# A change to a kernel

A Trainium2 kernel in raw Bass. Each change is traced through the code before it is run; then its result is given, and at the end why.

## The inputs

The reference program's inputs, by name, type and shape:

~~~text
L0_attn_x: float32 [2, 1024, 128]
L0_attn_w_qkv: float32 [128, 384]
L0_attn_w_out: float32 [128, 128]
L0_attn_head_scales: float32 [8]
L0_ffn_norm1_w: float32 [128]
L0_ffn_norm2_w: float32 [128]
L0_ffn_Wq: float32 [128, 128]
L0_ffn_Wdkv: float32 [64, 128]
L0_ffn_Wuk: float32 [128, 64]
L0_ffn_Wuv: float32 [128, 64]
L0_ffn_Wo: float32 [128, 128]
L0_ffn_ln_g: float32 [64]
L0_ffn_ln_b: float32 [64]
L0_ffn_gate_w: float32 [4, 128]
L0_ffn_gate_b: float32 [4]
L0_ffn_W1: float32 [4, 512, 128]
L0_ffn_b1: float32 [4, 512]
L0_ffn_W2: float32 [4, 128, 512]
L0_ffn_b2: float32 [4, 128]
~~~

## The kernel

This version passes the check below. Parts that the changes do not touch are left out, as marked.

~~~python
from contextlib import ExitStack
import numpy as np
import concourse.bass as bass
from concourse import mybir
F32 = mybir.dt.float32
BF16 = mybir.dt.bfloat16
I32 = mybir.dt.int32
ALU = mybir.AluOpType
ACT = mybir.ActivationFunctionType
AX_X = mybir.AxisListType.X
P = 128
B, T, C = 2, 1024, 128
NT = B * T // P
TB = T // P
NB = B * T // 512
HG = 4
VW = 32
E, HID = 4, 512
HC = HID // P
LAT = 64
SLOTS = 3
VSLOTS = 2
PSLOTS = 4
PARTS = 3
NEG = -1.0e30
class Attention:
    def __init__(self, n, hd, products, scale):
        self.n, self.hd, self.products, self.scale = n, hd, products, scale
        self.heads = C // hd
        self.gb = self.heads // HG
        self.groups = B * self.gb
        self.gw = HG * hd
        self.kprod = len(products) * hd
ATT = [Attention(0, 16, [(0, 0), (0, 1), (1, 0), (1, 1), (0, 2), (2, 0)], 16 ** -0.5),
       Attention(1, 8, [(0, 0), (0, 1), (1, 0), (1, 1), (0, 2), (2, 0), (1, 2), (2, 1)], 8 ** -0.5)]
KMAX = 96
KEXP = KMAX + 3
GROUPS = [(at, g) for at in ATT for g in range(at.groups)]
NF = len(GROUPS)
def exp_steps():
    out = []
    for qb in range(T // 512):
        for j in [*range(4 * qb, 4 * qb + 4), *range(4 * qb)]:
            lo = max(0, (j - 4 * qb) * P)
            out.append((qb, j, lo, 512 - lo, j >= 4 * qb))
    return out
STEPS = exp_steps()
NS = len(STEPS)
END = [max(s for s in range(NS) if STEPS[s][0] == qb) for qb in range(T // 512)]
def exp_units():
    out = []
    for s, (_, _, _, n, _) in enumerate(STEPS):
        nh = min(HG, 512 // n)
        out += [(s, h, nh) for h in range(0, HG, nh)]
    return out
UNITS = exp_units()
NU = len(UNITS)
LAST_UNIT = [max(v for v in range(NU) if UNITS[v][0] == s) for s in range(NS)]
MASKED = [s for s in range(NS) if STEPS[s][4]]
NM = len(MASKED)
def max_units():
    out = []
    for i in range(TB):
        for c in range(i // 4 + 1):
            w = min(512, (i + 1) * P - 512 * c)
            nh = min(HG, 512 // w)
            out += [(i, c, h, nh, w) for h in range(0, HG, nh)]
    return out
MAXES = max_units()
NX = len(MAXES)
assert NX % 2 == 0 and NS % PSLOTS == 0
LAG = 2
SCB, SCN = 0, 2
SIDE = [2, 3]
PVB = 4
MAXB, MAXN = 5, 3
def split_block(M):
    return M // 8, M // 4 % 2, M // 2 % 2, M % 2
def backbone():
    out = []
    for u in range(NX):
        out.append((-1 + u / (NX + 6), ("max", 0, u)))
    out += [(-0.1, ("combine", 0)), (-0.09, ("turnmax", 0)), (-0.08, ("rows", 0))]
    taken = [NX] + [0] * NF
    later = []
    total = HG * sum(st[3] for st in STEPS)
    for F in range(NF + 1):
        passed = 0
        def add(step, w=0):
            nonlocal passed
            pos = F + passed / total
            out.append((pos, step))
            passed += w
            for e in later:
                e[0] -= 1
            while later and later[0][0] <= 0:
                out.append((pos, later.pop(0)[1]))
            for G in range(F + 1, min(F + 3, NF)):
                lo, hi = MAX_LATE if G == ATT[0].groups else (max(MAX_SPREAD[0], 1 - G), MAX_SPREAD[1])
                while taken[G - 1] == NX and taken[G] < min(NX, int(NX * (F + passed / total - (G - 1) - lo) / (hi - lo))):
                    out.append((pos, ("max", G, taken[G])))
                    taken[G] += 1
                    if taken[G] == NX:
                        out.append((pos, ("combine", G)))
                        for wait, what in ((2, "turnmax"), (2, "rows")):
                            later.append([wait, (what, G)])
                        later.sort(key=lambda e: e[0])
        def product(s):
            if s >= LAG or F:
                G, r = (F, s - LAG) if s >= LAG else (F - 1, s - LAG + NS)
                add(("pv", G, r))
                if r in END:
                    q = END.index(r)
                    for wait, what in ((1, "evac"), (3, "turn")):
                        later.append([wait, (what, G, q)])
                    later.sort(key=lambda e: e[0])
        for s in range(NS if F < NF else LAG):
            units = [v for v in range(NU) if UNITS[v][0] == s] if F < NF else []
            for v in units:
                add(("scores", F, v), UNITS[v][2] * STEPS[s][3])
                if v == units[min(1, len(units) - 1)]:
                    product(s)
            if not units:
                product(s)
            elif STEPS[s][4]:
                out.append((out[-1][0], ("mask", F, s)))
    out += [(NF + 0.5, e[1]) for e in later]
    return out
MAX_SPREAD = (-0.2, 0.78)
MAX_LATE = (0.4, 0.9)
def before_first(b):
    out = [("feed", "x", b, 0), ("feat", "x", b, 0), ("feed", "x", b, 1), ("feat", "x", b, 1)]
    M0 = 4 * b
    for m in range(M0, M0 + 5):
        if m < M0 + 4:
            out.append(("proj", m, 0))
        if m > M0:
            out.append(("mid", m - 1))
        if m < M0 + 4:
            out.append(("hi", m))
        if m > M0:
            out += [("lo", m - 1), ("store", m - 1)]
            if m - 1 == 1:
                out.append(("load", 0, 0))
        if m < M0 + 4:
            out.append(("r1", m))
    for i in range(2):
        out += [("v_proj", 0, b, i), ("v_out", 0, b, i)]
    return out
def root(of, b, blocks):
    return [("root", of, b, blocks, part) for part in range(4)]
def rms(n, b, blocks):
    out = [("square", n, b, i) for i in blocks] + [("square_sum", n, b, i) for i in blocks]
    out += root(f"rms{n}", b, blocks) + [("hat", n, b, i) for i in blocks]
    for i in blocks:
        if n:
            out.append(("x12", b, i))
        out += [("feed", f"hat{n}", b, i), ("feat", f"hat{n}", b, i)]
    return out
def output(n, b, blocks):
    out = []
    for i in blocks:
        out += [("feed", f"att{n}", b, i), ("feat", f"att{n}", b, i)]
    for i in blocks:
        out += [("y", n, b, i), ("residual", n, b, i)]
    return out
def both(kind, *args):
    return [(kind, *args, i) for i in range(2)]
def between(b):
    out = output(0, b, (0, 1))
    out += both("moments", 0, b) + root("x1", b, (0, 1)) + both("layer_norm", 0, b)
    out += rms(0, b, (0, 1))
    M0 = 8 + 4 * b
    tail = {}
    def block(m):
        rest = tail.pop(m - 1, [])
        own = [("proj", m, 0), ("rotate", m, 0), ("proj", m, 1), ("rotate", m, 1), ("rotated", m)]
        tail[m] = [("hi", m), ("r1", m), ("mid", m), ("lo", m), ("store", m)]
        mixed = []
        for k in range(5):
            mixed.append(own[k])
            mixed += rest[k:k + 1]
        return mixed + ([("load", ATT[0].groups, 0)] if m == 10 else [])
    out += [("latent", b, 0), ("lat_copy", b, 0), ("latent", b, 1), ("lat_copy", b, 1)]
    q0 = block(M0)
    roots = root("latent", b, (0, 1))
    out += q0[:1] + [("lat_moments", b, 0)] + q0[1:3] + [("lat_moments", b, 1)] + q0[3:4] + roots[:2] + q0[4:] + roots[2:]
    q1 = block(M0 + 1)
    out += q1[:3] + both("lat_norm", b) + q1[3:]
    for i in range(2):
        out += [("lat_turn", b, i), ("lat_feat", b, i)]
    out += block(M0 + 2) + block(M0 + 3)
    v = []
    for i in range(2):
        v += [("v_proj", 1, b, i), ("v_out", 1, b, i)]
    last = tail.pop(M0 + 3)
    for k in range(5):
        out += [last[k]] + v[k:k + 1]
    return out
def ready(b, blocks):
    out = output(1, b, blocks) + rms(1, b, blocks)
    for i in blocks:
        out += [("gate", b, i), ("pick", b, i)]
    return out
def experts(b, i):
    out = []
    for c in range(E * HC + 2):
        if c < E * HC:
            out += [("hidden", b, i, c), ("relu", b, i, c)]
        if c % HC == 1 and c > HC:
            e = c // HC - 1
            out += [("expert", b, i, e, t) for t in range(4)] + [("pick_up", b, i, e)]
    return out + [("moments", 2, b, i)] + root("result", b, (i,)) + [("layer_norm", 2, b, i), ("out", b, i)]
READER = {"feed": "feat", "y": "residual", "latent": "lat_copy", "lat_turn": "lat_feat", "v_proj": "v_out",
          "gate": "pick", "hidden": "relu", "expert": "pick_up"}
LONG = {"layer_norm": 1.5, "hat": 2.0, "lat_norm": 2.0, "moments": 1.5, "pick": 1.5}
def spread(steps, first, last):
    total, passed, out = sum(LONG.get(s[0], 1.0) for s in steps), 0, []
    for s in steps:
        out.append((first + (last - first) * passed / total, s))
        passed += LONG.get(s[0], 1.0)
    return out
def loads(position, F):
    return [(position, ("load", F, k)) for k in range(2)]
def schedule():
    out = backbone()
    out += spread(before_first(0), -3, -2) + loads(-2, 0)[1:]
    out += spread(before_first(1), -1.5, -0.5) + [(-1.0, ("copy_v", 0)), *loads(-0.45, 1)]
    out += loads(0.02, 2) + loads(1.02, 3)
    out += [(0.05, ("weights",)), (0.7, ("partners",)), (0.6, ("b2_parts",))]
    out += [(-1.005 + 0.7 * F, ("pads", F)) for F in range(SLOTS)]
    out += spread(between(0), *BETWEEN[0]) + loads(BETWEEN[0][1], 4)[1:] + loads(BETWEEN[0][1], 5)
    out += spread(between(1), *BETWEEN[1])
    for F in range(6, NF):
        out += loads(F - 2 + 0.02, F)
    out += [(F - 1 + 0.4, ("copy_v", F)) for F in range(1, NF)]
    out += [(F - 2 + 0.1, ("zeros", F)) for F in range(ATT[0].groups, ATT[0].groups + SLOTS)]
    out += spread(ready(0, (0, 1)) + experts(0, 0) + experts(0, 1), *AFTER)
    out += spread(ready(1, (0,)), *LAST) + [(12.9, ("quiet",))]
    out += spread(experts(1, 0), 13, 14) + spread(ready(1, (1,)), 13, 13.7) + spread(experts(1, 1), 14, 15)
    return [s for _, s in sorted(out, key=lambda e: e[0])]
BETWEEN = [(2.21, 3.12), (4.21, 5.95)]
AFTER = (8.21, 11.7)
LAST = (11.71, 12.4)
SCHEDULE = schedule()
def plan():
    nth, bank_of, freed_by, turn_of = {}, {}, {}, {}
    seen, reader = {}, {}
    banks, nth_use = list(range(8)), {}
    for s in SCHEDULE:
        kind = s[0]
        seen[kind] = seen.get(kind, 0) + 1
        assert s not in nth
        nth[s] = seen[kind]
        if s == ("load", 0, 1):
            banks = [0, 1] + SIDE
        elif s == ("load", 2, 0):
            banks = SIDE
        elif kind == "quiet":
            banks = list(range(8))
        if kind == "expert" and s[4]:
            bank_of[s] = bank_of[s[:4] + (0,)]
        elif kind in READER or kind == "proj":
            bank = min((b for b in banks if b not in reader or reader[b] in nth), key=lambda b: nth_use.get(b, -1))
            nth_use[bank] = len(nth)
            bank_of[s] = bank
            if bank in reader:
                freed_by[s] = reader[bank]
            if kind == "proj":
                reader[bank] = ("r1", s[1]) if s[1] < 8 else ("rotate", s[1], s[2])
            else:
                reader[bank] = (READER[kind],) + s[1:4]
        if kind == "feed" and s[1][:3] == "att":
            assert ("turn", ATT[0].groups * int(s[1][3]) + ATT[int(s[1][3])].gb * (s[2] + 1) - 1, s[3]) in nth, s
        if kind in ("max", "turn", "turnmax"):
            turn_of[s] = len(turn_of) + 1
    return nth, bank_of, freed_by, turn_of
NTH, BANK_OF, FREED_BY, TURN_OF = plan()
STEP_KINDS = sorted({s[0] for s in SCHEDULE})
def nth(*step):
    return NTH[step]
def build(nc, a, out):
    ctx = ExitStack()
    with ctx:
        def sb(name, shape, dt=F32):
            return ctx.enter_context(nc.sbuf_tensor(name, shape, dt))
        def sem(name):
            return ctx.enter_context(nc.semaphore(name))
        ps = ctx.enter_context(nc.psum_tensor("ps", [P, 8, 512], F32))
        ident = sb("ident", [P, P])
# ... lines 291 to 319 left out
        feat = sb("feat", [P, B * T])
# ... lines 321 to 331 left out
        latT = work[0:LAT, 3072:4096]
        b2, b2r = rope[0:1, 0, :], rope[0:1, 1, :]
        b2s = parts[0:1, 2, :, :]
        qs = sb("qs", [P, SLOTS, HG, T], BF16)
        ks = sb("ks", [P, SLOTS, HG, T], BF16)
        vs = sb("vs", [P, VSLOTS, TB, HG * VW])
        pr = sb("pr", [P, PSLOTS, HG, 512])
        ot = sb("ot", [P, 2, 512])
        rc = sb("rc", [P, 2, 4, HG])
        mparts = sb("mparts", [P, SLOTS, HG, TB, 2])
        nmax = sb("nmax", [P, SLOTS, HG * TB])
        nrow = sb("nrow", [HG * TB, 2, P])
        nparts = sb("nparts", [HG * TB, SLOTS, 3, P], BF16)
        logit = sb("logit", [P, NT, E])
        lmax = sb("lmax", [P, NT])
        eq = sb("eq", [P, NT, E])
        onehot = sb("onehot", [P, NT, E])
        used = sb("used", [P, 2, NT])
        scr = [[nc.dram_tensor(f"scr{n}{k}", [3, B, C, T], BF16, kind="Internal").ap() for k in "qk"]
               for n in range(2)]
        done = {k: sem("done_" + k) for k in STEP_KINDS if k not in (
            "scores", "max", "store", "load", "rows", "out", "quiet", "weights", "turn", "turnmax",
            "b2_parts", "combine")}
# ... lines 355 to 361 left out
        given, taken = sem("given"), sem("taken")
        combined = sem("combined")
        ns_hi, ns_mid, np_ready = sem("ns_hi"), sem("ns_mid"), sem("np_ready")
        rc_done = sem("rc_done")
        stored = [sem(f"stored{i}") for i in range(PARTS)]
        qk_in = [sem(f"qk_in{i}") for i in range(SLOTS)]
        rows_in, out_done = sem("rows_in"), sem("out_done")
        block = ctx.enter_context(nc.Block())
        def loaded(F):
            return sum(32 * len(GROUPS[G][0].products) for G in range(F % SLOTS, F + 1, SLOTS))
        def stored_value(M):
            return 16 * (M // PARTS + 1)
        def scores_at(F, v):
            s, _, nh = UNITS[v]
            bank = ps[:, SCB + (F * NU + v) % SCN, 0:nh * STEPS[s][3]]
            return bank.rearrange("p (h n) -> p h n", h=nh)
        def turn_bank(*step):
            return ps[:, MAXB + TURN_OF[step] % MAXN, :]
        def maxes_at(F, u):
            _, _, _, nh, w = MAXES[u]
            return turn_bank("max", F, u)[:, 0:nh * w].rearrange("p (h w) -> p h w", h=nh)
        def by_group(at, b):
            return vall[:, b * T:(b + 1) * T].rearrange("p (g i w) -> p g i w", g=at.gb, i=TB)
        def side(*step):
            return ps[:, BANK_OF[step], :]
        def tiles(t, b, i):
            return t[:, block_tiles(b, i), :]
        def block_tiles(b, i):
            return slice(TB * b + 4 * i, TB * b + 4 * i + 4)
        def columns(b, i):
            return slice(b * T + i * 512, b * T + i * 512 + 512)
        @block.sync
        def _(sp):
# ... lines 395 to 401 left out
            def weights():
                for dst, src in [(w_out[:, :], "w_out"), (wq2[:, 0, :], "WqT"), (wdkv[:, :], "WdkvT"),
                                 (wuk[:, 0, :], "WukT"), (wuv[:, :], "WuvT"), (wo[:, :], "WoT"),
                                 (norm_w[:, 0:1], "norm1"), (norm_w[:, 1:2], "norm2"),
                                 (ln_gb[:, 0:1], "ln_g"), (ln_gb[:, 1:2], "ln_b"),
                                 (gate_w[:, :], "gateT"), (gate_b[:, :], "gate_b")]:
                    sp.dma_start(dst, a[src]).then_inc(w_in, 16)
                sp.dma_start(b2, a["b2"]).then_inc(b2_in, 16)
                sp.dma_start(cos[:, :], a["cos"]).then_inc(cs_in, 16)
                sp.dma_start(sin[:, :], a["sin"]).then_inc(cs_in, 16)
                for dst, src in [(w1[:, :], "W1T"), (w2[:, :, :], "W2T"), (b1[:, :], "b1T")]:
                    sp.dma_start(dst, a[src]).then_inc(moe_in, 16)
            def move_b2():
                sp.wait_ge(b2_split, 3)
                for p in range(3):
                    sp.dma_start(b2p[p:p + 1, :], b2s[:, p, :]).then_inc(b2_moved, 16)
            def store(M):
                n, b, k, i = split_block(M)
                sp.wait_ge(done["lo"], nth("lo", M))
                dst = scr[n][k][:, b, :, i * 512:(i + 1) * 512]
                sp.dma_start(dst.rearrange("a c t -> c a t"), parts[:, M % PARTS, :, :]).then_inc(stored[M % PARTS], 16)
            def load(F, k):
                at, g = GROUPS[F]
                first = 8 * at.n + 4 * (g // at.gb) + 2 * k
                for M in range(first, first + 2):
                    sp.wait_ge(stored[M % PARTS], stored_value(M))
                if F >= SLOTS:
                    sp.wait_ge(scored, (F - SLOTS + 1) * NU)
                for j, pair in enumerate(at.products):
                    src = scr[at.n][k][pair[k]].rearrange("b c t -> (b c) t")[g * at.gw:(g + 1) * at.gw, :]
                    sp.dma_start((qs, ks)[k][j * at.hd:(j + 1) * at.hd, F % SLOTS, :, :],
                                 src.rearrange("(h d) t -> d h t", d=at.hd)).then_inc(qk_in[F % SLOTS], 16)
            def rows(F):
                sp.wait_ge(np_ready, F + 1)
                for p in range(3):
                    sp.dma_start(qs[KMAX + p:KMAX + p + 1, F % SLOTS, :, :].rearrange("a h t -> a (h t)"),
                                 nparts[:, F % SLOTS, p, :]).then_inc(rows_in, 16)
            o_view = out.rearrange("b (t p) c -> p (b t) c", p=P)
            for kind, *args in SCHEDULE:
                if kind == "store":
# ... lines 442 to 456 left out
        def _(pool):
# ... lines 458 to 475 left out
            def pads(slot):
                pool.wait_ge(*before)
                pool.memset(ks[KMAX:KEXP, slot, :, :], 1.0).then_inc(done["pads"], 1)
                pool.wait_ge(done["pads"], nth("pads", slot))
            def zeros(F):
                pool.wait_ge(scored, (F - SLOTS + 1) * NU)
                pool.wait_ge(*before)
                pool.memset(qs[ATT[1].kprod:KMAX, F % SLOTS, :, :], 0.0).then_inc(done["zeros"], 1)
                pool.wait_ge(done["zeros"], nth("zeros", F))
            def copy_v(F):
                at, g = GROUPS[F]
                b = g // at.gb
                pool.wait_ge(done["v_out"], nth("v_out", at.n, b, 1))
                if F >= VSLOTS:
                    pool.wait_ge(done["pv"], nth("pv", F - VSLOTS, NS - 1))
                dst = vs[:, F % VSLOTS, :, :].rearrange("p t (h v) -> p t h v", v=VW)[:, :, :, 1:1 + at.hd]
                src = by_group(at, b)[:, g % at.gb, :, :].rearrange("p i (h d) -> p i h d", h=HG)
                pool.tensor_copy(dst, src).then_inc(done["copy_v"], 1)
            def mask(F, s):
                p = pr[:, s % PSLOTS, :, 0:P]
                pool.wait_ge(exped, nth("scores", F, LAST_UNIT[s]))
                pool.affine_select(out=p, in_=p, compare_op=ALU.is_ge, fill=0.0, base=0,
                                   pattern=[[0, HG], [1, P]], channel_multiplier=-1).then_inc(done["mask"], 1)
            for step in SCHEDULE:
# ... lines 500 to 508 left out
                elif kind == "rotated":
                    M, = args
# ... lines 511 to 514 left out
                elif kind == "r1" and args[0] >= 8:
                    M, = args
# ... lines 517 to 520 left out
                elif kind == "lo" and args[0] >= 4:
                    M, = args
# ... lines 523 to 543 left out
        def _(pe):
            def wait_bank(*step):
                if step in FREED_BY:
                    reader = FREED_BY[step]
                    pe.wait_ge(done[reader[0]], nth(*reader))
            def maxima(F, u):
                i, c, h0, nh, w = MAXES[u]
                bank = maxes_at(F, u)
                if F == 0 and u == 0:
                    pe.wait_ge(done["r1"], nth("r1", 3))
                    pe.wait_ge(done["v_out"], nth("v_out", 0, 0, 1))
                    pe.wait_ge(made, 7)
                if u == 0:
                    pe.wait_ge(qk_in[F % SLOTS], loaded(F))
                    if ("zeros", F) in NTH:
                        pe.wait_ge(done["zeros"], nth("zeros", F))
                if TURN_OF["max", F, u] > MAXN:
                    pe.wait_ge(taken, TURN_OF["max", F, u] - MAXN)
                diagonal = 512 * c + w == (i + 1) * P
                if diagonal:
                    pe.matmul(bank[:, :, w - P:w], identb[:, :], cmask[:, 0:nh, :], start=True, stop=False,
                              skip_group_check=True)
                for h in range(nh):
                    last = pe.matmul(bank[:, h, :], qs[0:KMAX, F % SLOTS, h0 + h, i * P:(i + 1) * P],
                                     ks[0:KMAX, F % SLOTS, h0 + h, 512 * c:512 * c + w],
                                     start=not diagonal, stop=True, skip_group_check=True)
                last.then_inc(given, 1)
            def scores(F, v):
                st, h0, nh = UNITS[v]
                qb, j, lo, n, _ = STEPS[st]
                if F == 0 and v == 0:
                    pe.wait_ge(done["r1"], nth("r1", 7))
                    pe.wait_ge(done["v_out"], nth("v_out", 0, 1, 1))
                if v == 0:
                    pe.wait_ge(rows_in, 48 * (F + 1))
                    if ("pads", F) in NTH:
                        pe.wait_ge(done["pads"], nth("pads", F))
                if F or v >= SCN:
                    pe.wait_ge(exped, nth("scores", F, v) - SCN)
                to = scores_at(F, v)
                for h in range(nh):
                    last = pe.matmul(to[:, h, :], ks[0:KEXP, F % SLOTS, h0 + h, j * P:(j + 1) * P],
                                     qs[0:KEXP, F % SLOTS, h0 + h, qb * 512 + lo:qb * 512 + lo + n],
                                     start=True, stop=True)
                last.then_inc(scored, 1)
            def weigh(F, st):
                qb, j, lo, n, diagonal = STEPS[st]
                if st == 0:
                    pe.wait_ge(done["copy_v"], nth("copy_v", F))
                if j == 4 * qb and (F or qb):
                    pe.wait_ge(done["evac"], nth("evac", F, qb) - 1)
                pe.wait_ge(exped, nth("scores", F, LAST_UNIT[st]))
                if diagonal:
                    pe.wait_ge(done["mask"], nth("mask", F, st))
                for h in range(HG):
                    last = pe.matmul(ps[VW * h:VW * (h + 1), PVB, lo:lo + n],
                                     vs[:, F % VSLOTS, j, VW * h:VW * (h + 1)], pr[:, st % PSLOTS, h, 0:n],
                                     start=(j == 4 * qb), stop=(st == END[qb]), skip_group_check=True)
                last.then_inc(done["pv"], 1)
            def turn(F, q):
                pe.wait_ge(done["evac"], nth("evac", F, q))
                pe.wait_ge(taken, TURN_OF["turn", F, q] - MAXN)
                bank = turn_bank("turn", F, q)
                for t in range(4):
                    last = pe.transpose(bank[:, t * P:(t + 1) * P], ot[:, q, t * P:(t + 1) * P], ident[:, :])
                last.then_inc(given, 1)
            def turn_max(F):
                pe.wait_ge(combined, F + 1)
                pe.wait_ge(taken, TURN_OF["turnmax", F] - MAXN)
                pe.transpose(turn_bank("turnmax", F)[0:HG * TB, 0:P], nmax[:, F % SLOTS, :], ident[:, :]).then_inc(given, 1)
            def feed(src, b, i):
                if src == "x":
                    pe.wait_ge(x_in[2 * b + i], 16)
                    tile = [x0[:, TB * b + 4 * i + t, :] for t in range(4)]
                elif src[:3] == "att":
                    at = ATT[int(src[3])]
                    F = GROUPS.index((at, at.gb * (b + 1) - 1))
                    pe.wait_ge(taken, TURN_OF["turn", F, i])
                    tile = [att[:, 4 * i + t, b * C:(b + 1) * C] for t in range(4)]
                else:
                    pe.wait_ge(done["hat"], nth("hat", int(src[3]), b, i))
                    tile = [xn[:, TB * b + 4 * i + t, :] for t in range(4)]
                wait_bank("feed", src, b, i)
                bank = side("feed", src, b, i)
                for t in range(4):
                    last = pe.transpose(bank[:, t * P:(t + 1) * P], tile[t], ident[:, :])
                last.then_inc(done["feed"], 1)
# ... lines 631 to 646 left out
            def by_tiles(step, src, weight, width=C):
                wait_bank(*step)
                for t in range(4):
                    last = pe.matmul(side(*step)[:, t * width:(t + 1) * width], src[:, t * P:(t + 1) * P], weight,
                                     start=True, stop=True)
                last.then_inc(done[step[0]], 1)
            def expert(b, i, e, t):
                to = side("expert", b, i, e, t)[:, t * P:(t + 1) * P]
                wait_bank("expert", b, i, e, t)
                pe.wait_ge(done["relu"], nth("relu", b, i, e * HC + HC - 1))
                pe.matmul(to, ones3[0:3, :], b2p[0:3, e * C:(e + 1) * C], start=True, stop=False, skip_group_check=True)
                for c in range(HC):
                    last = pe.matmul(to, hid[:, e % 2, c, t * P:(t + 1) * P], w2[:, e * HC + c, :],
                                     start=False, stop=(c == HC - 1), skip_group_check=True)
                last.then_inc(done["expert"], 1)
# ... lines 662 to 722 left out
        def _(act):
            for step in SCHEDULE:
# ... lines 725 to 746 left out
                elif kind == "hi":
                    M, = args
# ... lines 749 to 757 left out
                elif kind == "mid":
                    M, = args
                    act.wait_ge(done["r1"], nth("r1", M))
                    act.copy(parts[:, M % PARTS, 1, :], rest[:, M % 2, :]).then_inc(done["mid"], 1)
                elif kind == "v_out":
# ... lines 763 to 765 left out
                    if n == 1:
                        F = ATT[0].gb * (b + 1) - 1
# ... lines 768 to 799 left out
        def _(dve):
            linked = [0]
            def link(ins):
                linked[0] += 1
                ins.then_inc(dchain, 1)
                dve.wait_ge(dchain, linked[0])
            def combine(F):
                dve.wait_ge(taken, TURN_OF["max", F, NX - 1])
                dve.tensor_reduce(nmax[:, F % SLOTS, :], mparts[:, F % SLOTS, :, :, :].rearrange("p h i c -> p (h i) c"),
                                  AX_X, ALU.max, negate=True).then_inc(combined, 1)
            def split_max(F):
                index = TURN_OF["turnmax", F]
                src, np = turn_bank("turnmax", F)[0:HG * TB, 0:P], nparts[:, F % SLOTS, :, :]
                dve.wait_ge(given, index)
                dve.tensor_copy(np[:, 0, :], src).then_inc(ns_hi, 1)
                dve.wait_ge(ns_hi, F + 1)
                dve.tensor_tensor(nrow[:, 0, :], src, np[:, 0, :], ALU.subtract).then_inc(taken, 1)
                dve.wait_ge(taken, index)
                dve.tensor_copy(np[:, 1, :], nrow[:, 0, :]).then_inc(ns_mid, 1)
                dve.wait_ge(ns_mid, F + 1)
                dve.tensor_tensor(np[:, 2, :], nrow[:, 0, :], np[:, 1, :], ALU.subtract).then_inc(np_ready, 1)
            def normalise(F, q):
                at, g = GROUPS[F]
                src = turn_bank("turn", F, q).rearrange("p (t h v) -> p t h v", t=4, h=HG)
                dve.wait_ge(given, TURN_OF["turn", F, q])
                dve.reciprocal(rc[:, q, :, :], src[:, :, :, 0]).then_inc(rc_done, 1)
                dve.wait_ge(rc_done, 2 * F + q + 1)
                dst = att[:, 4 * q:4 * q + 4, g * at.gw:(g + 1) * at.gw].rearrange("p i (h d) -> p i h d", h=HG)
                w = rc[:, q, :, :].unsqueeze(3).broadcast_to([P, 4, HG, at.hd])
                dve.tensor_tensor(dst, src[:, :, :, 1:1 + at.hd], w, ALU.mult).then_inc(taken, 1)
            def moments(src, tiles):
                for t in tiles:
                    last = dve.bn_stats(stats[:, t, :], src(t))
                link(last)
                for t in tiles:
                    last = dve.bn_aggr(mv[:, t, :], stats[:, t, :])
                return last
# ... lines 837 to 857 left out
            def b2_parts():
                dve.wait_ge(b2_in, 16)
                dve.wait_ge(stored[2], stored_value(5))
                dve.tensor_copy(b2s[:, 0, :], b2).then_inc(b2_split, 1)
                dve.wait_ge(b2_split, 1)
                link(dve.tensor_tensor(b2r, b2, b2s[:, 0, :], ALU.subtract))
                dve.tensor_copy(b2s[:, 1, :], b2r).then_inc(b2_split, 1)
                dve.wait_ge(b2_split, 2)
                dve.tensor_tensor(b2s[:, 2, :], b2r, b2s[:, 1, :], ALU.subtract).then_inc(b2_split, 1)
            def partners():
                dve.wait_ge(w_in, 16 * 12)
                half = ATT[1].hd // 2
                for w in (wq2, wuk):
                    own = w[:, 0, :].rearrange("p (h d) -> p h d", d=2 * half)
                    pair = w[:, 1, :].rearrange("p (h d) -> p h d", d=2 * half)
                    link(dve.tensor_scalar(pair[:, :, 0:half], own[:, :, half:2 * half], -1.0, None, ALU.mult))
                    link(dve.tensor_copy(pair[:, :, half:2 * half], own[:, :, 0:half]))
                dve.engine_nop().then_inc(done["partners"], 1)
# ... lines 876 to 900 left out
            for step in SCHEDULE:
# ... lines 902 to 920 left out
                elif kind == "r1" and args[0] < 8:
                    M, = args
# ... lines 923 to 927 left out
                elif kind == "lo" and args[0] < 4:
                    M, = args
# ... lines 930 to 1001 left out
OUT = ((B, T, C), "float32")
def shape_constants():
    half = ATT[1].hd // 2
    inv = (np.float32(1.0) / np.power(np.float32(10000.0), np.arange(half, dtype=np.float32) / np.float32(half))).astype(np.float32)
    angle = (np.arange(T, dtype=np.float32)[None, :] * inv[:, None]).astype(np.float32)
    angle = np.tile(angle, (C // half, 1))
    signs = np.array([[(i >> 2 & 1) * 2 - 1, (i >> 1 & 1) * 2 - 1, (i & 1) * 2 - 1] for i in range(8)], np.float32)
    return {"cos": np.cos(angle), "sin": np.sin(angle), "sign": np.tile(signs.reshape(1, 24), (P, 1))}
def kernel(L0_attn_x, L0_attn_w_qkv, L0_attn_w_out, L0_attn_head_scales, L0_ffn_norm1_w, L0_ffn_norm2_w,
# ... lines 1011 to 1014 left out
    given = {
        "x": L0_attn_x, "w_qkv": L0_attn_w_qkv, "w_out": L0_attn_w_out,
        "hs": np.broadcast_to(np.asarray(L0_attn_head_scales)[None, :], (P, 8)),
        "norm1": np.asarray(L0_ffn_norm1_w)[:, None], "norm2": np.asarray(L0_ffn_norm2_w)[:, None],
        "WqT": np.asarray(L0_ffn_Wq).T, "WdkvT": np.asarray(L0_ffn_Wdkv).T, "WukT": np.asarray(L0_ffn_Wuk).T,
        "WuvT": np.asarray(L0_ffn_Wuv).T, "WoT": np.asarray(L0_ffn_Wo).T,
# ... lines 1021 to 1028 left out
    for name, value in given.items():
        v = np.ascontiguousarray(value)
        arrays[f"in_{name}"] = v
        aps[name] = nc.dram_tensor(f"in_{name}", v.shape, mybir.dt.from_np(v.dtype), kind="ExternalInput").ap()
    out = nc.dram_tensor("out_0", OUT[0], F32, kind="ExternalOutput").ap()
# ... lines 1034 to 1037 left out
~~~

## The check

Each version is built for the chip and then run in the instruction-level simulator with its race detector on. The run must end, and the outputs must be finite and agree with the reference within bounds. A version can fail by a data race, a semaphore race, a deadlock, NaN or inf, wrong values, a read of memory that it has not written, or a refusal by the build. The simulator fills memory that was never written with NaN and refuses most reads of bytes that still belong to an earlier tile.

## Change 1, to the kernel above

~~~diff
--- before.py
+++ after.py
@@ -68,6 +68,7 @@
     return out
 MAXES = max_units()
 NX = len(MAXES)
+NX0 = sum(m[0] < 4 for m in MAXES)
 assert NX % 2 == 0 and NS % PSLOTS == 0
 LAG = 2
 SCB, SCN = 0, 2
@@ -75,13 +76,18 @@
 PVB = 4
 MAXB, MAXN = 5, 3
 def split_block(M):
-    return M // 8, M // 4 % 2, M // 2 % 2, M % 2
+    n, b = M // 8, M // 4 % 2
+    return (n, b, M // 2 % 2, M % 2) if n else (n, b, M % 2, M // 2 % 2)
+def block_of(n, b, k, i):
+    return 8 * n + 4 * b + (2 * k + i if n else 2 * i + k)
 def backbone():
     out = []
-    for u in range(NX):
-        out.append((-1 + u / (NX + 6), ("max", 0, u)))
-    out += [(-0.1, ("combine", 0)), (-0.09, ("turnmax", 0)), (-0.08, ("rows", 0))]
-    taken = [NX] + [0] * NF
+    for u in range(NX0):
+        out.append((-1 + 0.8 * u / NX0, ("max", 0, u)))
+    out += [(-0.15, ("combine", 0, 0)), (-0.14, ("turnmax", 0, 0)), (-0.13, ("rows", 0, 0))]
+    for u in range(NX0, NX0 + FIRST_LEAD):
+        out.append((-0.12 + 0.1 * (u - NX0) / FIRST_LEAD, ("max", 0, u)))
+    taken = [NX0 + FIRST_LEAD] + [0] * NF
     later = []
     total = HG * sum(st[3] for st in STEPS)
     for F in range(NF + 1):
@@ -95,15 +101,21 @@
                 e[0] -= 1
             while later and later[0][0] <= 0:
                 out.append((pos, later.pop(0)[1]))
+            while F == 0 and taken[0] < min(NX, NX0 + int((NX - NX0) * passed / (FIRST_MAX * total))):
+                out.append((pos, ("max", 0, taken[0])))
+                taken[0] += 1
+                if taken[0] == NX:
+                    out.append((pos, ("combine", 0, 1)))
+                    later.extend([[1, ("turnmax", 0, 1)], [1, ("rows", 0, 1)]])
             for G in range(F + 1, min(F + 3, NF)):
-                lo, hi = MAX_LATE if G == ATT[0].groups else (max(MAX_SPREAD[0], 1 - G), MAX_SPREAD[1])
+                lo, hi = FIRST_SPREAD if G == 1 else MAX_LATE if G == ATT[0].groups else (max(MAX_SPREAD[0], 1 - G), MAX_SPREAD[1])
                 while taken[G - 1] == NX and taken[G] < min(NX, int(NX * (F + passed / total - (G - 1) - lo) / (hi - lo))):
                     out.append((pos, ("max", G, taken[G])))
                     taken[G] += 1
                     if taken[G] == NX:
-                        out.append((pos, ("combine", G)))
+                        out.append((pos, ("combine", G, 2)))
                         for wait, what in ((2, "turnmax"), (2, "rows")):
-                            later.append([wait, (what, G)])
+                            later.append([wait, (what, G, 2)])
                         later.sort(key=lambda e: e[0])
         def product(s):
             if s >= LAG or F:
@@ -116,6 +128,10 @@
                     later.sort(key=lambda e: e[0])
         for s in range(NS if F < NF else LAG):
             units = [v for v in range(NU) if UNITS[v][0] == s] if F < NF else []
+            if F == 0 and s == END[0] + 1:
+                for u in range(taken[1], FIRST_FILL):
+                    out.append((out[-1][0], ("max", 1, u)))
+                taken[1] = max(taken[1], FIRST_FILL)
             for v in units:
                 add(("scores", F, v), UNITS[v][2] * STEPS[s][3])
                 if v == units[min(1, len(units) - 1)]:
@@ -128,11 +144,18 @@
     return out
 MAX_SPREAD = (-0.2, 0.78)
 MAX_LATE = (0.4, 0.9)
+FIRST_MAX = 0.2
+FIRST_SPREAD = (0.25, 0.82)
+FIRST_FILL = 8
+FIRST_LEAD = 5
 def before_first(b):
-    out = [("feed", "x", b, 0), ("feat", "x", b, 0), ("feed", "x", b, 1), ("feat", "x", b, 1)]
+    out = []
     M0 = 4 * b
     for m in range(M0, M0 + 5):
         if m < M0 + 4:
+            i = split_block(m)[3]
+            if m % 2 == 0:
+                out += [("feed", "x", b, i), ("feat", "x", b, i)]
             out.append(("proj", m, 0))
         if m > M0:
             out.append(("mid", m - 1))
@@ -140,8 +163,8 @@
             out.append(("hi", m))
         if m > M0:
             out += [("lo", m - 1), ("store", m - 1)]
-            if m - 1 == 1:
-                out.append(("load", 0, 0))
+            if b == 0 and m % 2 == 0:
+                out += [("load", 0, k, m // 2 - 1) for k in range(2)]
         if m < M0 + 4:
             out.append(("r1", m))
     for i in range(2):
@@ -180,7 +203,7 @@
         for k in range(5):
             mixed.append(own[k])
             mixed += rest[k:k + 1]
-        return mixed + ([("load", ATT[0].groups, 0)] if m == 10 else [])
+        return mixed + ([("load", ATT[0].groups, 0, 2)] if m == 10 else [])
     out += [("latent", b, 0), ("lat_copy", b, 0), ("latent", b, 1), ("lat_copy", b, 1)]
     q0 = block(M0)
     roots = root("latent", b, (0, 1))
@@ -221,12 +244,14 @@
         passed += LONG.get(s[0], 1.0)
     return out
 def loads(position, F):
-    return [(position, ("load", F, k)) for k in range(2)]
+    if F >= ATT[0].groups:
+        return [(position, ("load", F, k, 2)) for k in range(2)]
+    return [(position, ("load", F, k, i)) for i in range(2) for k in range(2)]
 def schedule():
     out = backbone()
-    out += spread(before_first(0), -3, -2) + loads(-2, 0)[1:]
-    out += spread(before_first(1), -1.5, -0.5) + [(-1.0, ("copy_v", 0)), *loads(-0.45, 1)]
-    out += loads(0.02, 2) + loads(1.02, 3)
+    out += spread(before_first(0), -2, -1.02) + [(-0.6, ("copy_v", 0)), *loads(-0.9, 1)]
+    out += spread(before_first(1), *SECOND)
+    out += loads(SECOND[1], 2) + loads(1.02, 3)
     out += [(0.05, ("weights",)), (0.7, ("partners",)), (0.6, ("b2_parts",))]
     out += [(-1.005 + 0.7 * F, ("pads", F)) for F in range(SLOTS)]
     out += spread(between(0), *BETWEEN[0]) + loads(BETWEEN[0][1], 4)[1:] + loads(BETWEEN[0][1], 5)
@@ -239,6 +264,7 @@
     out += spread(ready(1, (0,)), *LAST) + [(12.9, ("quiet",))]
     out += spread(experts(1, 0), 13, 14) + spread(ready(1, (1,)), 13, 13.7) + spread(experts(1, 1), 14, 15)
     return [s for _, s in sorted(out, key=lambda e: e[0])]
+SECOND = (-0.5, 0.4)
 BETWEEN = [(2.21, 3.12), (4.21, 5.95)]
 AFTER = (8.21, 11.7)
 LAST = (11.71, 12.4)
@@ -246,16 +272,17 @@
 def plan():
     nth, bank_of, freed_by, turn_of = {}, {}, {}, {}
     seen, reader = {}, {}
-    banks, nth_use = list(range(8)), {}
+    banks, nth_use = [0, 1, *SIDE, PVB], {}
     for s in SCHEDULE:
         kind = s[0]
         seen[kind] = seen.get(kind, 0) + 1
         assert s not in nth
         nth[s] = seen[kind]
-        if s == ("load", 0, 1):
-            banks = [0, 1] + SIDE
-        elif s == ("load", 2, 0):
+        if kind == "scores" and s[1] == 0 and s[2] < SCN:
             banks = SIDE
+            freed_by[s] = reader[SCB + s[2]]
+        elif s == ("pv", 0, 0):
+            freed_by[s] = reader[PVB]
         elif kind == "quiet":
             banks = list(range(8))
         if kind == "expert" and s[4]:
@@ -332,16 +359,16 @@
         latT = work[0:LAT, 3072:4096]
         b2, b2r = rope[0:1, 0, :], rope[0:1, 1, :]
         b2s = parts[0:1, 2, :, :]
-        qs = sb("qs", [P, SLOTS, HG, T], BF16)
+        qs = sb("qs", [P, SLOTS, HG * T], BF16)
         ks = sb("ks", [P, SLOTS, HG, T], BF16)
         vs = sb("vs", [P, VSLOTS, TB, HG * VW])
         pr = sb("pr", [P, PSLOTS, HG, 512])
         ot = sb("ot", [P, 2, 512])
         rc = sb("rc", [P, 2, 4, HG])
         mparts = sb("mparts", [P, SLOTS, HG, TB, 2])
-        nmax = sb("nmax", [P, SLOTS, HG * TB])
+        nmax = sb("nmax", [P, SLOTS + 1, HG * TB])
         nrow = sb("nrow", [HG * TB, 2, P])
-        nparts = sb("nparts", [HG * TB, SLOTS, 3, P], BF16)
+        nparts = sb("nparts", [HG * TB, SLOTS + 1, 3, P], BF16)
         logit = sb("logit", [P, NT, E])
         lmax = sb("lmax", [P, NT])
         eq = sb("eq", [P, NT, E])
@@ -364,11 +391,18 @@
         ns_hi, ns_mid, np_ready = sem("ns_hi"), sem("ns_mid"), sem("np_ready")
         rc_done = sem("rc_done")
         stored = [sem(f"stored{i}") for i in range(PARTS)]
-        qk_in = [sem(f"qk_in{i}") for i in range(SLOTS)]
-        rows_in, out_done = sem("rows_in"), sem("out_done")
+        qk_in = [[sem(f"qk_in{i}{j}") for j in range(2)] for i in range(SLOTS)]
+        rows_first, rows_in, out_done = sem("rows_first"), sem("rows_in"), sem("out_done")
         block = ctx.enter_context(nc.Block())
-        def loaded(F):
-            return sum(32 * len(GROUPS[G][0].products) for G in range(F % SLOTS, F + 1, SLOTS))
+        def queries(F, height, h, lo, n):
+            at = HG * 512 * (lo // 512) + h * 512 + lo % 512 if GROUPS[F][0].n == 0 else h * T + lo
+            return qs[0:height, F % SLOTS, at:at + n]
+        def loaded(F, i):
+            return sum(32 * len(GROUPS[G][0].products) for G in range(F % SLOTS, F + 1, SLOTS)
+                       if i == 0 or GROUPS[G][0].n == 0)
+        def maxima_of(F, q):
+            cols, place = (HG * TB, F % SLOTS) if q == 2 else (HG * TB // 2, (SLOTS, 0)[q])
+            return cols, place, F + 1 + (q > 0)
         def stored_value(M):
             return 16 * (M // PARTS + 1)
         def scores_at(F, v):
@@ -420,22 +454,32 @@
                 sp.wait_ge(done["lo"], nth("lo", M))
                 dst = scr[n][k][:, b, :, i * 512:(i + 1) * 512]
                 sp.dma_start(dst.rearrange("a c t -> c a t"), parts[:, M % PARTS, :, :]).then_inc(stored[M % PARTS], 16)
-            def load(F, k):
+            def load(F, k, half):
                 at, g = GROUPS[F]
-                first = 8 * at.n + 4 * (g // at.gb) + 2 * k
-                for M in range(first, first + 2):
+                for i in ((half,), (half,), (0, 1))[half]:
+                    M = block_of(at.n, g // at.gb, k, i)
                     sp.wait_ge(stored[M % PARTS], stored_value(M))
                 if F >= SLOTS:
                     sp.wait_ge(scored, (F - SLOTS + 1) * NU)
+                cols = (slice(0, T // 2), slice(T // 2, T), slice(0, T))[half]
                 for j, pair in enumerate(at.products):
-                    src = scr[at.n][k][pair[k]].rearrange("b c t -> (b c) t")[g * at.gw:(g + 1) * at.gw, :]
-                    sp.dma_start((qs, ks)[k][j * at.hd:(j + 1) * at.hd, F % SLOTS, :, :],
-                                 src.rearrange("(h d) t -> d h t", d=at.hd)).then_inc(qk_in[F % SLOTS], 16)
-            def rows(F):
-                sp.wait_ge(np_ready, F + 1)
+                    src = scr[at.n][k][pair[k]].rearrange("b c t -> (b c) t")[g * at.gw:(g + 1) * at.gw, cols]
+                    part = slice(j * at.hd, (j + 1) * at.hd)
+                    if k == 1:
+                        to = ks[part, F % SLOTS, :, cols]
+                    else:
+                        to = qs[part, F % SLOTS, (slice(0, HG * 512), slice(HG * 512, HG * T), slice(0, HG * T))[half]]
+                        to = to.rearrange("p (h t) -> p h t", h=HG)
+                    sp.dma_start(to, src.rearrange("(h d) t -> d h t", d=at.hd)).then_inc(qk_in[F % SLOTS][half % 2], 16)
+            def rows(F, q):
+                n, place, nth_split = maxima_of(F, q)
+                sp.wait_ge(np_ready, nth_split)
+                cols = (slice(0, HG * 512), slice(HG * 512, HG * T), slice(0, HG * T))[q]
                 for p in range(3):
-                    sp.dma_start(qs[KMAX + p:KMAX + p + 1, F % SLOTS, :, :].rearrange("a h t -> a (h t)"),
-                                 nparts[:, F % SLOTS, p, :]).then_inc(rows_in, 16)
+                    to, src = qs[KMAX + p:KMAX + p + 1, F % SLOTS, cols], nparts[0:n, place, p, :]
+                    if q == 2 and GROUPS[F][0].n == 0:
+                        to = to.rearrange("a (c x) -> a c x", c=2)
+                    sp.dma_start(to, src).then_inc(rows_in if q else rows_first, 16)
             o_view = out.rearrange("b (t p) c -> p (b t) c", p=P)
             for kind, *args in SCHEDULE:
                 if kind == "store":
@@ -480,7 +524,7 @@
             def zeros(F):
                 pool.wait_ge(scored, (F - SLOTS + 1) * NU)
                 pool.wait_ge(*before)
-                pool.memset(qs[ATT[1].kprod:KMAX, F % SLOTS, :, :], 0.0).then_inc(done["zeros"], 1)
+                pool.memset(qs[ATT[1].kprod:KMAX, F % SLOTS, :], 0.0).then_inc(done["zeros"], 1)
                 pool.wait_ge(done["zeros"], nth("zeros", F))
             def copy_v(F):
                 at, g = GROUPS[F]
@@ -550,11 +594,11 @@
                 i, c, h0, nh, w = MAXES[u]
                 bank = maxes_at(F, u)
                 if F == 0 and u == 0:
-                    pe.wait_ge(done["r1"], nth("r1", 3))
-                    pe.wait_ge(done["v_out"], nth("v_out", 0, 0, 1))
                     pe.wait_ge(made, 7)
+                if u == NX0 and GROUPS[F][0].n == 0:
+                    pe.wait_ge(qk_in[F % SLOTS][1], loaded(F, 1))
                 if u == 0:
-                    pe.wait_ge(qk_in[F % SLOTS], loaded(F))
+                    pe.wait_ge(qk_in[F % SLOTS][0], loaded(F, 0))
                     if ("zeros", F) in NTH:
                         pe.wait_ge(done["zeros"], nth("zeros", F))
                 if TURN_OF["max", F, u] > MAXN:
@@ -564,18 +608,21 @@
                     pe.matmul(bank[:, :, w - P:w], identb[:, :], cmask[:, 0:nh, :], start=True, stop=False,
                               skip_group_check=True)
                 for h in range(nh):
-                    last = pe.matmul(bank[:, h, :], qs[0:KMAX, F % SLOTS, h0 + h, i * P:(i + 1) * P],
+                    last = pe.matmul(bank[:, h, :], queries(F, KMAX, h0 + h, i * P, P),
                                      ks[0:KMAX, F % SLOTS, h0 + h, 512 * c:512 * c + w],
                                      start=not diagonal, stop=True, skip_group_check=True)
                 last.then_inc(given, 1)
             def scores(F, v):
                 st, h0, nh = UNITS[v]
                 qb, j, lo, n, _ = STEPS[st]
-                if F == 0 and v == 0:
-                    pe.wait_ge(done["r1"], nth("r1", 7))
-                    pe.wait_ge(done["v_out"], nth("v_out", 0, 1, 1))
+                wait_bank("scores", F, v)
+                if F == 0 and UNITS[v] == (END[0] + 1, 0, 1):
+                    pe.wait_ge(rows_in, 48)
                 if v == 0:
-                    pe.wait_ge(rows_in, 48 * (F + 1))
+                    if F:
+                        pe.wait_ge(rows_in, 48 * (F + 1))
+                    else:
+                        pe.wait_ge(rows_first, 48)
                     if ("pads", F) in NTH:
                         pe.wait_ge(done["pads"], nth("pads", F))
                 if F or v >= SCN:
@@ -583,11 +630,12 @@
                 to = scores_at(F, v)
                 for h in range(nh):
                     last = pe.matmul(to[:, h, :], ks[0:KEXP, F % SLOTS, h0 + h, j * P:(j + 1) * P],
-                                     qs[0:KEXP, F % SLOTS, h0 + h, qb * 512 + lo:qb * 512 + lo + n],
+                                     queries(F, KEXP, h0 + h, qb * 512 + lo, n),
                                      start=True, stop=True)
                 last.then_inc(scored, 1)
             def weigh(F, st):
                 qb, j, lo, n, diagonal = STEPS[st]
+                wait_bank("pv", F, st)
                 if st == 0:
                     pe.wait_ge(done["copy_v"], nth("copy_v", F))
                 if j == 4 * qb and (F or qb):
@@ -607,10 +655,11 @@
                 for t in range(4):
                     last = pe.transpose(bank[:, t * P:(t + 1) * P], ot[:, q, t * P:(t + 1) * P], ident[:, :])
                 last.then_inc(given, 1)
-            def turn_max(F):
-                pe.wait_ge(combined, F + 1)
-                pe.wait_ge(taken, TURN_OF["turnmax", F] - MAXN)
-                pe.transpose(turn_bank("turnmax", F)[0:HG * TB, 0:P], nmax[:, F % SLOTS, :], ident[:, :]).then_inc(given, 1)
+            def turn_max(F, q):
+                n, place, nth_split = maxima_of(F, q)
+                pe.wait_ge(combined, nth_split)
+                pe.wait_ge(taken, TURN_OF["turnmax", F, q] - MAXN)
+                pe.transpose(turn_bank("turnmax", F, q)[0:n, 0:P], nmax[:, place, 0:n], ident[:, :]).then_inc(given, 1)
             def feed(src, b, i):
                 if src == "x":
                     pe.wait_ge(x_in[2 * b + i], 16)
@@ -803,21 +852,32 @@
                 linked[0] += 1
                 ins.then_inc(dchain, 1)
                 dve.wait_ge(dchain, linked[0])
-            def combine(F):
-                dve.wait_ge(taken, TURN_OF["max", F, NX - 1])
-                dve.tensor_reduce(nmax[:, F % SLOTS, :], mparts[:, F % SLOTS, :, :, :].rearrange("p h i c -> p (h i) c"),
-                                  AX_X, ALU.max, negate=True).then_inc(combined, 1)
-            def split_max(F):
-                index = TURN_OF["turnmax", F]
-                src, np = turn_bank("turnmax", F)[0:HG * TB, 0:P], nparts[:, F % SLOTS, :, :]
+            def combine(F, q):
+                n, place, _ = maxima_of(F, q)
+                tiles_of = (slice(0, TB // 2), slice(TB // 2, TB), slice(0, TB))[q]
+                last_unit = (NX0 if q == 0 else NX) - 1
+                dve.wait_ge(taken, TURN_OF["max", F, last_unit])
+                to = nmax[:, place, 0:n]
+                if q == 2 and GROUPS[F][0].n == 0:
+                    for half in range(2):
+                        ins = dve.tensor_reduce(to[:, 16 * half:16 * half + 16].rearrange("p (h i) -> p h i", h=HG),
+                                                mparts[:, F % SLOTS, :, 4 * half:4 * half + 4, :], AX_X, ALU.max, negate=True)
+                    ins.then_inc(combined, 1)
+                else:
+                    dve.tensor_reduce(to.rearrange("p (h i) -> p h i", h=HG), mparts[:, F % SLOTS, :, tiles_of, :],
+                                      AX_X, ALU.max, negate=True).then_inc(combined, 1)
+            def split_max(F, q):
+                n, place, nth_split = maxima_of(F, q)
+                index = TURN_OF["turnmax", F, q]
+                src, np = turn_bank("turnmax", F, q)[0:n, 0:P], nparts[0:n, place, :, :]
                 dve.wait_ge(given, index)
                 dve.tensor_copy(np[:, 0, :], src).then_inc(ns_hi, 1)
-                dve.wait_ge(ns_hi, F + 1)
-                dve.tensor_tensor(nrow[:, 0, :], src, np[:, 0, :], ALU.subtract).then_inc(taken, 1)
+                dve.wait_ge(ns_hi, nth_split)
+                dve.tensor_tensor(nrow[0:n, 0, :], src, np[:, 0, :], ALU.subtract).then_inc(taken, 1)
                 dve.wait_ge(taken, index)
-                dve.tensor_copy(np[:, 1, :], nrow[:, 0, :]).then_inc(ns_mid, 1)
-                dve.wait_ge(ns_mid, F + 1)
-                dve.tensor_tensor(np[:, 2, :], nrow[:, 0, :], np[:, 1, :], ALU.subtract).then_inc(np_ready, 1)
+                dve.tensor_copy(np[:, 1, :], nrow[0:n, 0, :]).then_inc(ns_mid, 1)
+                dve.wait_ge(ns_mid, nth_split)
+                dve.tensor_tensor(np[:, 2, :], nrow[0:n, 0, :], np[:, 1, :], ALU.subtract).then_inc(np_ready, 1)
             def normalise(F, q):
                 at, g = GROUPS[F]
                 src = turn_bank("turn", F, q).rearrange("p (t h v) -> p t h v", t=4, h=HG)
~~~

### Trace

1. Hunks in order.
   - `NX0` is added. `split_block` swaps k and i for n=0; `block_of` is its inverse.
   - `backbone` splits group 0's maxima into two halves, with `combine`, `turnmax` and `rows` keyed (F, q). It adds `FIRST_LEAD` 5, `FIRST_FILL` 8, `FIRST_MAX` and `FIRST_SPREAD`.
   - `before_first` feeds x just in time and emits half loads. `loads` gains a half. `before_first(1)` now spans -0.5 to 0.4.
   - `plan` uses side banks 0 to 4 until `("scores",0,0)`, then `SIDE`. New `freed_by` entries cover scores 0, scores 1 and pv 0.
   - `qs` is flattened, and `nmax` and `nparts` get a fourth place. `qk_in` becomes 3x2 semaphores, and `rows_first` is new.
   - `load`, `rows`, `zeros`, `maxima`, `scores`, `weigh`, `turn_max`, `combine` and `split_max` follow. Waits on r1 3, r1 7, v_out(0,0,1) and v_out(0,1,1) are removed from PE.

2. Block numbering. n=0: M=0..3 gives (k,i) = (0,0),(1,0),(0,1),(1,1), and `block_of(0,b,k,i)=4b+2i+k` inverts it. n=1 keeps 8+4b+2k+i. `load(0,0,0)` waits M=0, stored[0]>=16; `load(0,1,1)` waits M=3, stored[0]>=32. In `before_first(0)` the loads at m=2 follow store(1) and those at m=4 follow store(3). `load(4,0,2)` waits M=8 and 9, and sits after block 10, which carries store(9). The order holds.

3. Unit counts. i=0..3 gives 1+2+4+4, so NX0=11. i=4..7 gives 5+6+8+8=27, so NX=38, still even. Units 0 to 10 read keys below 512 and queries below 512, so half 0 alone suffices. u==11 waits half 1 before any read past 512.

4. `qk_in` counts. A half load of group 0 is 6 products x 2 x 16 = 192, and `loaded(0,0)` = `loaded(0,1)` = 192. Group 3, slot 0: 384 in each half. Group 4, slot 1: index 0 holds 192+256=448, as `loaded(4,0)` gives. Could group 3's DMA feed group 0's wait? `load(3,...)` first waits `scored` >= NU, after both waits on PE. It cannot.

5. Layout of `qs`. For n=0 `queries` gives 2048*(lo//512)+512h+lo%512. Half loads write slices 0:2048 and 2048:4096 viewed (h t), t=512: the same addresses. For n=1 it is 1024h+lo, and the load uses the full view. Score steps with qb=0 stay in half 0 (lo+n=512). `rows(0,0)` sends 16 partitions of 128, ordered (h i), to 0:2048, matching. For q=2 with n=0, `combine` writes columns 16*half+(h i), matching the two halves. The split destination `[1,2,2048]` has the element count of the source `[32,128]`.

6. Row semaphores. (0,0) uses place 3, count 1; (0,1) place 0, count 2; F=1 place 1, count 3; F=3 place 0, count 5. DVE reuses place 0 only after `turnmax` of group 3, which PE issues after its own `rows_in` waits. Could `rows_in` >= 48 be met by group 1's rows? Group 1's maxima end near 0.82, while the wait is at `UNITS[v] == (4,0,1)`, position 5120/18432=0.278. PE order puts the wait first. `rows(0,1)` is emitted near 0.2 (s=2), ahead of it, so SP reaches it without needing a later PE step.

7. Group 0's late maxima. `taken[0]` starts at 16 and reaches 38 once passed/total passes 0.2, before s==4. The fill then emits group 1 units 0 to 7 with group 0 finished. `later` is empty when ("turnmax",0,1) and ("rows",0,1) enter, because evac first arises at r=3, s=5; they pop in order on the next add.

8. Does a new `freed_by` entry point to a reader scheduled after the scores, with group 0's maxima ahead of that reader on DVE? That would be a cycle.
   - Banks rotate by least use: feed x00→0, proj0→1, proj1→2, feed x01→3, proj2→4, proj3→0, v_proj→1, v_proj→2.
   - Second half: feed x10→3, proj4→4, proj5→0, feed x11→1, proj6→2.
   - `before_first(1)` has 32 steps, 0.028 each; index 17 (store 5) lies at -0.022 and index 18 (r1 6) at 0.006.
   - scores 0 waits r1 5 (index 10), scores 1 waits feat x11 (index 12), pv 0 waits r1 4 (index 4). All precede 0. The late reader, r1 6, belongs to bank 2, which is in `SIDE`.
   - proj7 then takes bank 3, v_proj takes 2 and then 3, each with its reader already in `nth`. No cycle.

9. Removed waits. `maxima` lost r1 3 and v_out. Its banks are 5, 6 and 7, which no side step uses before `quiet`, and `made` 7 stays. `scores` lost r1 7 and v_out; banks 0 and 1 are covered by step 8. Bank 4 is covered by `wait_bank("pv", F, st)`, and V data by `copy_v` at -0.6, which waits v_out(0,0,1).

10. DVE. Each `combine` waits `taken` of its last unit. For q=2, n=0, the first of two reduces carries no increment; the second does, on the same queue. The Trainium skill's PSUM page calls the VectorE queue strict FIFO, and on that ground the second reduce's increment is taken to cover the first; the skill's VectorE page warns that same-engine reads need a semaphore. Neither reduce reads the other, and PE waits for the second. `split_max` keeps its waits with consistent counts. The c=1 entries for tiles 0 to 3 were read before as well; PE still waits `made` before the first unit.

11. Shared counters. `done["lo"]` is raised by DVE for M<4 and by GpSimd from M=4. r1(4) follows lo(3) on DVE, and mid(4) waits r1(4), so lo(4) is ordered if it waits mid; its waits are left out. `weights` at 0.05 now precedes store(6) and store(7) on SP. Its destinations are declared in lines left out, so an alias cannot be judged. `b2_parts` at 0.6 waits stored[2]>=32, which is store(5).

12. Hidden bodies. `project` and part of `hi`, `r1`, `lo` and `pick` are left out; whether each takes k and i from `split_block`, and feat by its own i, is unseen. Growth in SBUF is 128+768 bytes per partition, with four more semaphores; the full sum cannot be formed.

13. Weighing. No printed line shows a fault. The riskiest new access is the scores and pv write into banks that carried projections. It is closed by `freed_by[s] = reader[SCB + s[2]]` and `freed_by[s] = reader[PVB]`, whose readers all lie before position 0. A pass is forecast, with residual doubt on hidden projection lines and on early `weights`.

Verdict before the run: it passes the check (chance of passing: 77 in 100).

### Result

The version passed the check. It also gave the right result on a Trainium2 chip.

## Why change 1 passed

A near version deadlocked:

~~~text
DeadlockException: Deadlock detected!
simulate(): machine quiescent with 26 timeline(s) still parked — deadlock:
  core 0 I-1315: parked on SemWait { wait: SyncWait { sync_type: semaphore, id: 174, ant_name: Some("rows_in"), wait_mode: sem_ge_imm, wait_value: Some(96), wait_reg: None }, receive_overhead_ns: 12 }
  core 0 I-190: parked on SemWait { wait: SyncWait { sync_type: semaphore, id: 162, ant_name: Some("np_ready"), wait_mode: sem_ge_imm, wait_value: Some(3), wait_reg: None }, receive_overhead_ns: 0 }
[cut]
~~~

From that version to this one:

~~~diff
--- before.py
+++ after.py
@@ -86,5 +86,7 @@
         out.append((-1 + 0.8 * u / NX0, ("max", 0, u)))
     out += [(-0.15, ("combine", 0, 0)), (-0.14, ("turnmax", 0, 0)), (-0.13, ("rows", 0, 0))]
-    taken = [NX0] + [0] * NF
+    for u in range(NX0, NX0 + FIRST_LEAD):
+        out.append((-0.12 + 0.1 * (u - NX0) / FIRST_LEAD, ("max", 0, u)))
+    taken = [NX0 + FIRST_LEAD] + [0] * NF
     later = []
     total = HG * sum(st[3] for st in STEPS)
@@ -144,6 +146,7 @@
 MAX_LATE = (0.4, 0.9)
 FIRST_MAX = 0.2
-FIRST_SPREAD = (0.22, 0.95)
+FIRST_SPREAD = (0.25, 0.82)
 FIRST_FILL = 8
+FIRST_LEAD = 5
 def before_first(b):
     out = []
~~~

The easiest place to break was the point where group 1's rows meet group 1's first scores. `scores(1, 0)` waits `pe.wait_ge(rows_in, 48 * (F + 1))`, that is 96. Those rows need `np_ready` 3, hence PE's own `turnmax` of group 1, so PE must issue `turnmax` first.

`total` is 18432. With `FIRST_SPREAD = (0.22, 0.95)`, `taken[1]` reaches 38 only when passed/total is at least 0.95. The last step of group 0 stands at 17408 (0.944) after its second unit and at 17920 (0.972) after its third. `combine` goes out there, and `turnmax` and `rows` must wait two more adds. The fourth unit is the first. The second is `("scores", 1, 0)`, which `add` appends before it pops `later`. PE then parks on `rows_in` 96 and SP on `np_ready` 3, the two waits in the message. The rule comes from the code: one engine runs its stream in order.

`FIRST_SPREAD = (0.25, 0.82)` completes the maxima at 15360 (0.833), and both entries pop two adds later, inside group 0. The pads, load and bank waits were not the cause. `FIRST_LEAD` only moves group 0's later maxima earlier; alone it would leave the 0.95 order unchanged (not run).

The trace in hindsight. The forecast was right, but the risk that sank the near version was not closed. Step 6 gave "Group 1's maxima end near 0.82" only to order the wait for 48. No step placed `turnmax` and `rows` of group 1 before `scores(1, 0)`.

Step 7, "emits group 1 units 0 to 7": false. At 5120 the formula already gives 1, so unit 0 is out and the fill emits 1 to 7.

Step 6, "DVE reuses place 0 only after `turnmax` of group 3": false for `nmax`, which `combine` of group 3 rewrites before that `turnmax`. Its wait on `taken` covers this, since PE issues those maxima after `turnmax(0, 1)`.

Steps 11 and 12 left the early `weights` and the hidden projection bodies open; the pass settles both for this version.

To carry over. When a schedule constant stretches work whose result the same engine later waits for, count the exact add at which the last unit and its delayed followers come out, and compare it with the position of the consuming wait in that engine's stream.
